# Pacing of the TensorE warm-up matmuls against the first embedding gather on the Pool queue

A Trainium2 kernel in raw Bass, reviewed for correctness before it was run.

## The reference

~~~python
import numpy as np
import jax
import jax.numpy as jnp
def _softmax(x, axis=-1):
    return jax.nn.softmax(x, axis=axis)
def _gelu(x):
    return jax.nn.gelu(x, approximate=True)
def _silu(x):
    return jax.nn.silu(x)
def _sigmoid(x):
    return jax.nn.sigmoid(x)
def _layernorm(x, axis=-1, eps=1e-05):
    m = jnp.mean(x, axis=axis, keepdims=True)
    v = jnp.var(x, axis=axis, keepdims=True)
    return (x - m) / jnp.sqrt(v + eps)
def _scatter_add(tgt, idx, src, axis=0):
    return tgt.at[idx].add(src)
def _segment_sum(src, seg, n):
    return jax.ops.segment_sum(src, seg, n)
kernel_name = 'mk_dlrm_tower_d1_rec_r8_d1eba5'
def setup_inputs(seed: int=0):
    np.random.seed(seed)
    _w = jnp.asarray
    def _rec_inputs():
        import jax
        import jax.numpy as jnp
        _tk = jax.random.key(seed)
        dense_ctx = jax.random.normal(jax.random.fold_in(_tk, 190), (1024, 16), jnp.float32)
        ids = jnp.stack([jax.random.randint(jax.random.fold_in(_tk, 200 + f), (1024,), 0, v, jnp.int32) for f, v in enumerate([125000, 125000, 1250, 1250, 1000, 12500, 1000, 1000, 1000, 1250, 12500, 125000, 1250, 12500, 1250, 1000, 1250, 1250, 125000, 125000, 12500, 1000, 1000, 1250, 12500, 12500, 12500, 1250, 1250, 12500, 1250, 125000, 12500, 1250, 1250, 12500, 1000, 1000, 1250])], axis=1)
        tbl_0 = 0.05 * jax.random.normal(jax.random.fold_in(_tk, 500 + 0), (125000, 32), jnp.float32)
        tbl_1 = 0.05 * jax.random.normal(jax.random.fold_in(_tk, 500 + 1), (125000, 32), jnp.float32)
        tbl_2 = 0.05 * jax.random.normal(jax.random.fold_in(_tk, 500 + 2), (1250, 32), jnp.float32)
        tbl_3 = 0.05 * jax.random.normal(jax.random.fold_in(_tk, 500 + 3), (1250, 32), jnp.float32)
        tbl_4 = 0.05 * jax.random.normal(jax.random.fold_in(_tk, 500 + 4), (1000, 32), jnp.float32)
        tbl_5 = 0.05 * jax.random.normal(jax.random.fold_in(_tk, 500 + 5), (12500, 32), jnp.float32)
        tbl_6 = 0.05 * jax.random.normal(jax.random.fold_in(_tk, 500 + 6), (1000, 32), jnp.float32)
        tbl_7 = 0.05 * jax.random.normal(jax.random.fold_in(_tk, 500 + 7), (1000, 32), jnp.float32)
        tbl_8 = 0.05 * jax.random.normal(jax.random.fold_in(_tk, 500 + 8), (1000, 32), jnp.float32)
        tbl_9 = 0.05 * jax.random.normal(jax.random.fold_in(_tk, 500 + 9), (1250, 32), jnp.float32)
        tbl_10 = 0.05 * jax.random.normal(jax.random.fold_in(_tk, 500 + 10), (12500, 32), jnp.float32)
        tbl_11 = 0.05 * jax.random.normal(jax.random.fold_in(_tk, 500 + 11), (125000, 32), jnp.float32)
        tbl_12 = 0.05 * jax.random.normal(jax.random.fold_in(_tk, 500 + 12), (1250, 32), jnp.float32)
        tbl_13 = 0.05 * jax.random.normal(jax.random.fold_in(_tk, 500 + 13), (12500, 32), jnp.float32)
        tbl_14 = 0.05 * jax.random.normal(jax.random.fold_in(_tk, 500 + 14), (1250, 32), jnp.float32)
        tbl_15 = 0.05 * jax.random.normal(jax.random.fold_in(_tk, 500 + 15), (1000, 32), jnp.float32)
        tbl_16 = 0.05 * jax.random.normal(jax.random.fold_in(_tk, 500 + 16), (1250, 32), jnp.float32)
        tbl_17 = 0.05 * jax.random.normal(jax.random.fold_in(_tk, 500 + 17), (1250, 32), jnp.float32)
        tbl_18 = 0.05 * jax.random.normal(jax.random.fold_in(_tk, 500 + 18), (125000, 32), jnp.float32)
        tbl_19 = 0.05 * jax.random.normal(jax.random.fold_in(_tk, 500 + 19), (125000, 32), jnp.float32)
        tbl_20 = 0.05 * jax.random.normal(jax.random.fold_in(_tk, 500 + 20), (12500, 32), jnp.float32)
        tbl_21 = 0.05 * jax.random.normal(jax.random.fold_in(_tk, 500 + 21), (1000, 32), jnp.float32)
        tbl_22 = 0.05 * jax.random.normal(jax.random.fold_in(_tk, 500 + 22), (1000, 32), jnp.float32)
        tbl_23 = 0.05 * jax.random.normal(jax.random.fold_in(_tk, 500 + 23), (1250, 32), jnp.float32)
        tbl_24 = 0.05 * jax.random.normal(jax.random.fold_in(_tk, 500 + 24), (12500, 32), jnp.float32)
        tbl_25 = 0.05 * jax.random.normal(jax.random.fold_in(_tk, 500 + 25), (12500, 32), jnp.float32)
        tbl_26 = 0.05 * jax.random.normal(jax.random.fold_in(_tk, 500 + 26), (12500, 32), jnp.float32)
        tbl_27 = 0.05 * jax.random.normal(jax.random.fold_in(_tk, 500 + 27), (1250, 32), jnp.float32)
        tbl_28 = 0.05 * jax.random.normal(jax.random.fold_in(_tk, 500 + 28), (1250, 32), jnp.float32)
        tbl_29 = 0.05 * jax.random.normal(jax.random.fold_in(_tk, 500 + 29), (12500, 32), jnp.float32)
        tbl_30 = 0.05 * jax.random.normal(jax.random.fold_in(_tk, 500 + 30), (1250, 32), jnp.float32)
        tbl_31 = 0.05 * jax.random.normal(jax.random.fold_in(_tk, 500 + 31), (125000, 32), jnp.float32)
        tbl_32 = 0.05 * jax.random.normal(jax.random.fold_in(_tk, 500 + 32), (12500, 32), jnp.float32)
        tbl_33 = 0.05 * jax.random.normal(jax.random.fold_in(_tk, 500 + 33), (1250, 32), jnp.float32)
        tbl_34 = 0.05 * jax.random.normal(jax.random.fold_in(_tk, 500 + 34), (1250, 32), jnp.float32)
        tbl_35 = 0.05 * jax.random.normal(jax.random.fold_in(_tk, 500 + 35), (12500, 32), jnp.float32)
        tbl_36 = 0.05 * jax.random.normal(jax.random.fold_in(_tk, 500 + 36), (1000, 32), jnp.float32)
        tbl_37 = 0.05 * jax.random.normal(jax.random.fold_in(_tk, 500 + 37), (1000, 32), jnp.float32)
        tbl_38 = 0.05 * jax.random.normal(jax.random.fold_in(_tk, 500 + 38), (1250, 32), jnp.float32)
        _rk = jax.random.fold_in(_tk, 7)
        W_top1 = 0.0693375 * jax.random.normal(jax.random.fold_in(_tk, 801), (208, 512), jnp.float32)
        W_top2 = 0.0441942 * jax.random.normal(jax.random.fold_in(_tk, 802), (512, 256), jnp.float32)
        W_top3 = 0.0625 * jax.random.normal(jax.random.fold_in(_tk, 803), (256, 1), jnp.float32)
        b_top1 = jnp.zeros((512,), jnp.float32)
        b_top2 = jnp.zeros((256,), jnp.float32)
        return (dense_ctx, ids, tbl_0, tbl_1, tbl_2, tbl_3, tbl_4, tbl_5, tbl_6, tbl_7, tbl_8, tbl_9, tbl_10, tbl_11, tbl_12, tbl_13, tbl_14, tbl_15, tbl_16, tbl_17, tbl_18, tbl_19, tbl_20, tbl_21, tbl_22, tbl_23, tbl_24, tbl_25, tbl_26, tbl_27, tbl_28, tbl_29, tbl_30, tbl_31, tbl_32, tbl_33, tbl_34, tbl_35, tbl_36, tbl_37, tbl_38, W_top1, b_top1, W_top2, b_top2, W_top3)
    dense_ctx, ids, tbl_0, tbl_1, tbl_2, tbl_3, tbl_4, tbl_5, tbl_6, tbl_7, tbl_8, tbl_9, tbl_10, tbl_11, tbl_12, tbl_13, tbl_14, tbl_15, tbl_16, tbl_17, tbl_18, tbl_19, tbl_20, tbl_21, tbl_22, tbl_23, tbl_24, tbl_25, tbl_26, tbl_27, tbl_28, tbl_29, tbl_30, tbl_31, tbl_32, tbl_33, tbl_34, tbl_35, tbl_36, tbl_37, tbl_38, W_top1, b_top1, W_top2, b_top2, W_top3 = _rec_inputs()
    def _L0_rec_setup():
        import jax, jax.numpy as jnp
        import numpy as np
        LAYER_SIZES = (128, 128)
        def _cin_layer(h0, h, W):
            F0, Fi = (h0.shape[1], h.shape[1])
            K = W.shape[1]
            Wr = W.reshape(F0, Fi, K)
            return jnp.einsum('bid,bjd,ijk->bkd', h0, h, Wr)
        key = jax.random.key(seed)
        k1, k2, k3 = jax.random.split(key, 3)
        B, F0, D = (256, 39, 32)
        F1 = LAYER_SIZES[0] // 2
        x = jax.random.normal(k1, (B, F0, D), dtype=jnp.float32)
        W1 = jax.random.normal(k2, (F0 * F0, LAYER_SIZES[0]), dtype=jnp.float32) * 0.05
        W2 = jax.random.normal(k3, (F0 * F1, LAYER_SIZES[1]), dtype=jnp.float32) * 0.05
        return {'x': x, 'W1': W1, 'W2': W2}
    _L0_rec_all = _L0_rec_setup()
    _L0_rec_in = {k: v for k, v in _L0_rec_all.items() if k in ('W1', 'W2')}
    del _L0_rec_all
    return {'dense_ctx': dense_ctx, 'ids': ids, 'tbl_0': tbl_0, 'tbl_1': tbl_1, 'tbl_2': tbl_2, 'tbl_3': tbl_3, 'tbl_4': tbl_4, 'tbl_5': tbl_5, 'tbl_6': tbl_6, 'tbl_7': tbl_7, 'tbl_8': tbl_8, 'tbl_9': tbl_9, 'tbl_10': tbl_10, 'tbl_11': tbl_11, 'tbl_12': tbl_12, 'tbl_13': tbl_13, 'tbl_14': tbl_14, 'tbl_15': tbl_15, 'tbl_16': tbl_16, 'tbl_17': tbl_17, 'tbl_18': tbl_18, 'tbl_19': tbl_19, 'tbl_20': tbl_20, 'tbl_21': tbl_21, 'tbl_22': tbl_22, 'tbl_23': tbl_23, 'tbl_24': tbl_24, 'tbl_25': tbl_25, 'tbl_26': tbl_26, 'tbl_27': tbl_27, 'tbl_28': tbl_28, 'tbl_29': tbl_29, 'tbl_30': tbl_30, 'tbl_31': tbl_31, 'tbl_32': tbl_32, 'tbl_33': tbl_33, 'tbl_34': tbl_34, 'tbl_35': tbl_35, 'tbl_36': tbl_36, 'tbl_37': tbl_37, 'tbl_38': tbl_38, 'W_top1': W_top1, 'b_top1': b_top1, 'W_top2': W_top2, 'b_top2': b_top2, 'W_top3': W_top3, 'L0_rec_W1': _L0_rec_in['W1'], 'L0_rec_W2': _L0_rec_in['W2']}
def reference(dense_ctx, ids, tbl_0, tbl_1, tbl_2, tbl_3, tbl_4, tbl_5, tbl_6, tbl_7, tbl_8, tbl_9, tbl_10, tbl_11, tbl_12, tbl_13, tbl_14, tbl_15, tbl_16, tbl_17, tbl_18, tbl_19, tbl_20, tbl_21, tbl_22, tbl_23, tbl_24, tbl_25, tbl_26, tbl_27, tbl_28, tbl_29, tbl_30, tbl_31, tbl_32, tbl_33, tbl_34, tbl_35, tbl_36, tbl_37, tbl_38, W_top1, b_top1, W_top2, b_top2, W_top3, L0_rec_W1, L0_rec_W2):
    import jax
    import jax.numpy as jnp
    def _L0_rec_ref(x, W1, W2):
        import jax, jax.numpy as jnp
        import numpy as np
        LAYER_SIZES = (128, 128)
        def _cin_layer(h0, h, W):
            F0, Fi = (h0.shape[1], h.shape[1])
            K = W.shape[1]
            Wr = W.reshape(F0, Fi, K)
            return jnp.einsum('bid,bjd,ijk->bkd', h0, h, Wr)
        conv1 = _cin_layer(x, x, W1)
        half = LAYER_SIZES[0] // 2
        hidden1 = conv1[:, :half, :]
        final1 = conv1[:, half:, :]
        conv2 = _cin_layer(x, hidden1, W2)
        final = jnp.concatenate([final1, conv2], axis=1)
        return jnp.sum(final, axis=2)
    e = jnp.stack([tbl_0[ids[:, 0]], tbl_1[ids[:, 1]], tbl_2[ids[:, 2]], tbl_3[ids[:, 3]], tbl_4[ids[:, 4]], tbl_5[ids[:, 5]], tbl_6[ids[:, 6]], tbl_7[ids[:, 7]], tbl_8[ids[:, 8]], tbl_9[ids[:, 9]], tbl_10[ids[:, 10]], tbl_11[ids[:, 11]], tbl_12[ids[:, 12]], tbl_13[ids[:, 13]], tbl_14[ids[:, 14]], tbl_15[ids[:, 15]], tbl_16[ids[:, 16]], tbl_17[ids[:, 17]], tbl_18[ids[:, 18]], tbl_19[ids[:, 19]], tbl_20[ids[:, 20]], tbl_21[ids[:, 21]], tbl_22[ids[:, 22]], tbl_23[ids[:, 23]], tbl_24[ids[:, 24]], tbl_25[ids[:, 25]], tbl_26[ids[:, 26]], tbl_27[ids[:, 27]], tbl_28[ids[:, 28]], tbl_29[ids[:, 29]], tbl_30[ids[:, 30]], tbl_31[ids[:, 31]], tbl_32[ids[:, 32]], tbl_33[ids[:, 33]], tbl_34[ids[:, 34]], tbl_35[ids[:, 35]], tbl_36[ids[:, 36]], tbl_37[ids[:, 37]], tbl_38[ids[:, 38]]], axis=1)
    z = _L0_rec_ref(e, L0_rec_W1, L0_rec_W2)
    z = z.reshape(z.shape[0], -1)
    h = jnp.concatenate([z, dense_ctx], axis=1)
    h = jnp.maximum(h @ W_top1 + b_top1, 0.0)
    h = jnp.maximum(h @ W_top2 + b_top2, 0.0)
    y = h @ W_top3
    return y
_drawn_inputs = setup_inputs
def setup_inputs(seed=0):
    import zlib
    import numpy as np
    out = dict(_drawn_inputs(seed))
    spreads = {'b_top1': (0.0, 0.1), 'b_top2': (0.0, 0.1)}
    factors = {'tbl_0': 4.905,
     'tbl_1': 4.732,
     'tbl_2': 4.813,
     'tbl_3': 4.895,
     'tbl_4': 4.904,
     'tbl_5': 4.576,
     'tbl_6': 4.772,
     'tbl_7': 4.643,
     'tbl_8': 4.739,
     'tbl_9': 4.788,
     'tbl_10': 5.009,
     'tbl_11': 4.558,
     'tbl_12': 4.825,
     'tbl_13': 4.652,
     'tbl_14': 4.351,
     'tbl_15': 4.97,
     'tbl_16': 4.579,
     'tbl_17': 4.671,
     'tbl_18': 4.933,
     'tbl_19': 5.077,
     'tbl_20': 4.946,
     'tbl_21': 4.907,
     'tbl_22': 4.789,
     'tbl_23': 5.068,
     'tbl_24': 4.375,
     'tbl_25': 4.741,
     'tbl_26': 4.801,
     'tbl_27': 4.497,
     'tbl_28': 4.911,
     'tbl_29': 4.67,
     'tbl_30': 4.33,
     'tbl_31': 4.583,
     'tbl_32': 4.905,
     'tbl_33': 4.392,
     'tbl_34': 4.878,
     'tbl_35': 4.853,
     'tbl_36': 5.121,
     'tbl_37': 4.575,
     'tbl_38': 4.634,
     'L0_rec_W2': 5.796}
    for name, (base, spread) in spreads.items():
        noise = np.random.default_rng([zlib.crc32(name.encode()), seed]).standard_normal(out[name].shape)
        drawn = base * np.exp(spread * noise) if base else spread * noise
        out[name] = jnp.asarray(drawn.astype(out[name].dtype))
    for name, factor in factors.items():
        out[name] = (out[name] * factor).astype(out[name].dtype)
    return out
~~~

## The kernel before

This version failed with a semaphore race:

~~~text
SemaphoreRace: PE (I-1531) waits for semaphore $108 s_gath0 >= 512, which can be met by Pool (I-82) (incremented it to 16), Pool (I-85) (incremented it to 32), Pool (I-88) (incremented it to 48), Pool (I-91) (incremented it to 64), Pool (I-94) (incremented it to 80), Pool (I-97) (incremented it to 96), Pool (I-100) (incremented it to 112), Pool (I-103) (incremented it to 128), Pool (I-106) (incremented it to 144), Pool (I-109) (incremented it to 160), Pool (I-112) (incremented it to 176), Pool (I-115) (incremented it to 192), Pool (I-118) (incremented it to 208), Pool (I-121) (incremented it to 224), Pool (I-124) (incremented it to 240), Pool (I-127) (incremented it to 256), Pool (I-130) (incremented it to 272), Pool (I-133) (incremented it to 288), Pool (I-136) (incremented it to 304), Pool (I-139) (incremented it to 320), Pool (I-142) (incremented it to 336), Pool (I-145) (incremented it to 352), Pool (I-148) (incremented it to 368), Pool (I-151) (incremented it to 384), Pool (I-154) (incremented it to 400), Pool (I-157) (incremented it to 416), Pool (I-160) (incremented it to 432), Pool (I-163) (incremented it to 448), Pool (I-166) (incremented it to 464), Pool (I-169) (incremented it to 480), Pool (I-172) (incremented it to 496), Pool (I-175) (incremented it to 512) and also  [cut]
~~~

~~~python
def build(nc, dense_ctx, ids, tables, w1a, w1b, select, ident, w1, w2, wt1, bt1, wt2, bt2, wt3, out):
    from contextlib import ExitStack
    import concourse.bass as bass
    from concourse import mybir
    FP32 = mybir.dt.float32
    BF16 = mybir.dt.bfloat16
    I32 = mybir.dt.int32
    ALU = mybir.AluOpType
    ACT = mybir.ActivationFunctionType
    BATCH, F = ids.shape
    D = tables[0].shape[1]
    NCTX = dense_ctx.shape[1]
    K1 = w1.shape[1]
    HID = K1 // 2
    FIN1 = K1 - HID
    K2 = w2.shape[1]
    M1, M2 = wt2.shape
    ROWS = select.shape[0]
    NP = w1a.shape[1]
    P = 128
    G4 = P // D
    TB = P
    NTB = BATCH // TB
    TILES = TB // G4
    BLK = 8
    QB = TILES // BLK
    HALF = 512
    TH = HALF // P
    NH = BATCH // HALF
    TPH = NTB // NH
    ILO = (F + 1) // 2
    IHI = F - ILO
    THIRD = F // 3
    GPACK = [(0, F, 2 * THIRD), (64, 2 * THIRD, THIRD), (96, THIRD, 0)]
    GROWS = 96 + THIRD
    HXW = HID + F
    FILLS = [(0, 3), (3, 6), (6, 8)]
    NF = len(FILLS)
    NZ = 2 * NP
    BY_B0, BY_B1, SELF, BY_B2 = range(4)
    NG = 4
    Z_OF = [0, 4, 8, 10]
    ROOM = [0, 4, 0, 8]
    ROOM_AFTER = [-1, -2, 1, 0]
    WEIGHTS = [(1, 2), (3, 4), (0,), (5, 6)]
    MC1, MC2 = M1 // P, M2 // P
    NM = 2 + MC1 + MC2 + 1
    WARM = 8
    Z_FREE, MAIN_FREE, A_FREE, PG_FREE = 4, NG, 2, 2 + 2 * NF
    with ExitStack() as ctx:
        def sb(name, shape, dt=FP32):
            return ctx.enter_context(nc.sbuf_tensor(name, shape, dt))
        def pb(name):
            return ctx.enter_context(nc.psum_tensor(name, [P, 512], FP32))
        def sem(name):
            return ctx.enter_context(nc.semaphore(name))
        ids_sb = sb("ids_sb", [P, NTB, F], I32)
        idx = sb("idx", [P, F], I32)
        ident_f = sb("ident_f", [P, P])
        ident_b = sb("ident_b", [P, P], BF16)
        sel = sb("sel", [ROWS, 5 * ROWS], BF16)
        w1s = sb("w1s", [ROWS, NP, HID])
        w2f = sb("w2f", [P, ILO, K2])
        w1f = sb("w1f", [GROWS, THIRD, FIN1])
        wt1c = sb("wt1c", [K2, M1])
        wt1f = sb("wt1f", [FIN1 + NCTX, M1])
        wt2_sb = sb("wt2_sb", [P, MC1, M2])
        wt3_sb = sb("wt3_sb", [P, MC2])
        bt1_sb = sb("bt1_sb", [P, MC1])
        bt2_sb = sb("bt2_sb", [P, MC2])
        ctx_sb = sb("ctx_sb", [P, NTB, NCTX])
        gath = sb("gath", [P, F, D])
        xT = sb("xT", [P, F, TILES])
        resid = sb("resid", [P, BLK, F])
        parts = sb("parts", [P, 2, BLK, ROWS], BF16)
        xs = sb("xs", [ROWS, 2, 2 * HALF], BF16)
        hx = sb("hx", [P, QB, BLK, HXW])
        xblk = sb("xblk", [P, QB, BLK, G4, F])
        opA = sb("opA", [ROWS, 2, 2, 2, HALF])
        z = sb("z", [ROWS, 3 * 4, HALF])
        h_sb = sb("h_sb", [P, HALF])
        pq = sb("pq", [P, ILO, HALF])
        gq = sb("gq", [GROWS, THIRD, HALF])
        f1_sb = sb("f1_sb", [FIN1 + NCTX, HALF])
        rows_sb = sb("rows_sb", [FIN1 + NCTX, BATCH])
        ctxT = rows_sb[FIN1:, :]
        y_sb = rows_sb[0:1, :]
        w1a_sb = pq[0:ROWS, 8, 0:NP * HID].rearrange("p (n k) -> p n k", n=NP)
        w1b_sb = pq[0:ROWS, 9, 0:NP * HID].rearrange("p (n k) -> p n k", n=NP)
        sel_f = pq[0:ROWS, 10:12, :].rearrange("p a n -> p (a n)")[:, 0:5 * ROWS]
        w1f_swap = pq[0:64 + THIRD, 12:14, :].rearrange("p a n -> p (a n)")[:, 0:THIRD * FIN1].rearrange("p (s k) -> p s k", k=FIN1)
        gath_first = pq[:, 14:17, :].rearrange("p a n -> p (a n)")[:, 0:F * D].rearrange("p (f d) -> p f d", d=D)
        r1 = pq[:, 0:MC1, :]
        r2 = pq[:, MC1:MC1 + MC2, :]
        c2_sb = pq[0:K2, MC1 + MC2, :]
        bank_T = pb("bank_T")
        bank_A = [pb("bank_A0"), pb("bank_A1")]
        bank_B = [pb("bank_B0"), pb("bank_B1")]
        bank_H = pb("bank_H")
        bank_G = [pb("bank_G0"), pb("bank_G1")]
        partsT_ps = bank_T[:, :].bitcast(BF16)
        s_ids = sem("s_ids")
        s_sel = sem("s_sel")
        s_ident = sem("s_ident")
        s_w1 = sem("s_w1")
        s_ctx = sem("s_ctx")
        s_wfin = sem("s_wfin")
        s_w1f = sem("s_w1f")
        s_wmlp = sem("s_wmlp")
        s_gath0 = sem("s_gath0")
        s_gath = sem("s_gath")
        s_out = sem("s_out")
        s_const = sem("s_const")
        s_clear = sem("s_clear")
        s_xT = sem("s_xT")
        s_resid = sem("s_resid")
        s_low = sem("s_low")
        s_z = sem("s_z")
        s_idx = sem("s_idx")
        s_issue = sem("s_issue")
        s_high = sem("s_high")
        s_mid = sem("s_mid")
        s_xcopy = sem("s_xcopy")
        s_xs = sem("s_xs")
        s_opA = sem("s_opA")
        s_h = sem("s_h")
        s_hT = sem("s_hT")
        s_pgc = sem("s_pgc")
        s_ctxT = sem("s_ctxT")
        s_fc = sem("s_fc")
        s_ctxps = sem("s_ctxps")
        s_partsT = sem("s_partsT")
        s_A = sem("s_A")
        s_B = sem("s_B")
        s_main = sem("s_main")
        s_ht = sem("s_ht")
        s_pg = sem("s_pg")
        s_fin = sem("s_fin")
        block = ctx.enter_context(nc.Block())
        @block.sync
        def _(sp):
            sp.dma_start(ids_sb[:, :, :], ids.rearrange("(t p) f -> p t f", p=P)).then_inc(s_ids, 16)
            sp.dma_start(ident_f[:, :], ident).then_inc(s_ident, 16)
            sp.dma_start(sel_f[:, :], select).then_inc(s_sel, 16)
            sp.dma_start(w1a_sb[:, :, :], w1a).then_inc(s_w1, 16)
            sp.dma_start(w1b_sb[:, :, :], w1b).then_inc(s_w1, 16)
            sp.dma_start(ctx_sb[:, :, :], dense_ctx.rearrange("(t p) c -> p t c", p=P)).then_inc(s_ctx, 16)
            w2v = w2.rearrange("(i j) m -> j i m", j=HID)
            sp.wait_ge(s_clear, 1)
            sp.dma_start(w2f[0:HID, :, :], w2v[:, 0:ILO, :]).then_inc(s_wfin, 16)
            sp.dma_start(w2f[HID:P, 0:IHI, :], w2v[:, ILO:F, :]).then_inc(s_wfin, 16)
            w1v = w1.rearrange("(c i) k -> c i k", i=F)
            for p0, n, i0 in GPACK:
                sp.dma_start(w1f[p0:p0 + n, :, :], w1v[0:n, i0:i0 + THIRD, HID:K1]).then_inc(s_w1f, 16)
            w1t = w1.rearrange("(i c) k -> c i k", c=F)
            for p0, n, i0 in GPACK[:2]:
                sp.dma_start(w1f_swap[p0:p0 + i0, :, :], w1t[0:i0, i0:i0 + THIRD, HID:K1]).then_inc(s_w1f, 16)
            sp.dma_start(wt1c[:, :], wt1[FIN1:FIN1 + K2, :]).then_inc(s_wmlp, 16)
            sp.dma_start(wt1f[0:FIN1, :], wt1[0:FIN1, :]).then_inc(s_wmlp, 16)
            sp.dma_start(wt1f[FIN1:, :], wt1[FIN1 + K2:, :]).then_inc(s_wmlp, 16)
            sp.dma_start(wt2_sb[:, :, :], wt2.rearrange("(c p) m -> p c m", p=P)).then_inc(s_wmlp, 16)
            with nc.allow_non_contiguous_dma("three small vectors"):
                sp.dma_start(wt3_sb[:, :], wt3.rearrange("(c p) o -> p (c o)", p=P)).then_inc(s_wmlp, 16)
                sp.dma_start(bt1_sb[:, :], bt1.rearrange("(c p) -> p c", p=P)).then_inc(s_wmlp, 16)
                sp.dma_start(bt2_sb[:, :], bt2.rearrange("(c p) -> p c", p=P)).then_inc(s_wmlp, 16)
            sp.wait_ge(s_fc, NM * (NH + 1))
            sp.dma_start(out.rearrange("b o -> o b"), y_sb[:, :]).then_inc(s_out, 16)
            sp.wait_ge(s_out, 16)
        @block.gpsimd
        def _(pool):
            def gather(dst, indices, signal):
                for f in range(F):
                    pool.indirect_dma_start(
                        out=dst[:, f, :], out_offset=None, in_=tables[f],
                        in_offset=bass.IndirectOffsetOnAxis(ap=indices[:, f:f + 1], axis=0)).then_inc(signal, 16)
            pool.wait_ge(s_ids, 16)
            pool.sem_inc(s_issue, 1)
            gather(gath_first, ids_sb[:, 0, :], s_gath0)
            with pool.Fori(1, NTB) as t:
                with pool.If(t > 1):
                    pool.wait_ge(s_xT, t)
                nc.gpsimd.tensor_copy(idx[:, :], ids_sb[:, bass.ds(t, 1), :].rearrange("p a f -> p (a f)")).then_inc(s_idx, 1)
                pool.wait_ge(s_idx, t)
                pool.sem_inc(s_issue, 1)
                gather(gath, idx, s_gath)
        def x_tiles(q):
            return xT[:, :, q * BLK:(q + 1) * BLK].rearrange("p f t -> p t f")
        def part(q, n):
            return parts[:, q % 2, :, n * F:(n + 1) * F]
        @block.vector
        def _(dve):
            dve.wait_ge(s_ident, 16)
            nc.vector.tensor_copy(ident_b[:, :], ident_f[:, :])
            dve.wait_ge(s_sel, 16)
            nc.vector.tensor_copy(sel[:, :], sel_f[:, :])
            dve.wait_ge(s_w1, 32)
            nc.vector.tensor_tensor(w1s[:, :, :], w1a_sb[:, :, :], w1b_sb[:, :, :], ALU.add).then_inc(s_const, 1)
            nc.vector.memset(xblk[:, :, :, :, :], 0.0)
            nc.vector.memset(gq[:, :, :], 0.0)
            nc.vector.memset(w1f[:, :, :], 0.0)
            nc.vector.memset(w2f[HID:P, IHI:ILO, :], 0.0)
            nc.vector.memset(pq[HID:P, IHI:ILO, :], 0.0).then_inc(s_clear, 1)
            dve.wait_ge(s_w1f, 16 * 5)
            for n, (p0, _, i0) in enumerate(GPACK[:2]):
                nc.vector.tensor_tensor(w1f[p0:p0 + i0, :, :], w1f[p0:p0 + i0, :, :], w1f_swap[p0:p0 + i0, :, :],
                                        ALU.add).then_inc(s_const, 1)
            def transpose_tile(src):
                nc.vector.transpose(xT[:, :, :].rearrange("p f t -> p (f t)"),
                                    src.rearrange("p f d -> p (f d)")).then_inc(s_xT, 1)
            def residual(k, q):
                dve.wait_ge(s_high, k + 1)
                if not (isinstance(k, int) and k == 0):
                    dve.wait_ge(s_low, k)
                nc.vector.tensor_tensor(resid[:, :, :], x_tiles(q), part(q, 0), ALU.subtract).then_inc(s_resid, 1)
            def low_part(k, q):
                dve.wait_ge(s_mid, k + 1)
                nc.vector.tensor_tensor(part(q, 2), resid[:, :, :], part(q, 1), ALU.subtract).then_inc(s_low, 1)
            def products(k, q, group):
                a = opA[:, q % 2, :, :, :]
                dve.wait_ge(s_main, NG * k + ROOM_AFTER[group] + MAIN_FREE)
                for h in range(2):
                    if group == SELF:
                        nc.vector.tensor_tensor(z[:, ROOM[group] + h, :], a[:, 0, h, :], a[:, 1, h, :], ALU.mult).then_inc(s_z, 1)
                        continue
                    v = (BY_B0, BY_B1, BY_B2).index(group)
                    dve.wait_ge(s_B, 6 * k + 2 * v + h + 1)
                    for u in range(2):
                        if v == 0:
                            dve.wait_ge(s_opA, 4 * k + A_FREE + 2 * u + h + 1)
                        nc.vector.tensor_tensor(z[:, ROOM[group] + 2 * h + u, :], a[:, u, h, :],
                                                bank_B[h][0:ROWS, :], ALU.mult).then_inc(s_z, 1)
            dve.wait_ge(s_gath0, 16 * F)
            transpose_tile(gath_first)
            for q in range(2):
                dve.wait_ge(s_xT, 1)
                nc.vector.tensor_copy(part(q, 0), x_tiles(q)).then_inc(s_high, 1)
                residual(q, q)
                dve.wait_ge(s_resid, q + 1)
                nc.vector.tensor_copy(part(q, 1), resid[:, :, :]).then_inc(s_mid, 1)
                low_part(q, q)
            def next_tile(t):
                dve.wait_ge(s_xcopy, t * QB + 4)
                dve.wait_ge(s_gath, (t + 1) * (16 * F))
                transpose_tile(gath[:, :, :])
            with dve.Fori(0, NTB) as t:
                for q in range(QB):
                    k = t * QB + q
                    q2 = (q + 2) % QB
                    products(k, q, BY_B0)
                    if q == 2:
                        with dve.If(t > 0):
                            with dve.If(t < NTB - 1):
                                next_tile(t)
                    products(k, q, BY_B1)
                    products(k, q, SELF)
                    if q < 2:
                        residual(k + 2, q2)
                    elif q == 2:
                        with dve.If(t > 0):
                            with dve.If(t < NTB - 1):
                                residual(k + 2, q2)
                        with dve.If(t == 0):
                            next_tile(t)
                    else:
                        with dve.If(t < NTB - 1):
                            residual(k + 2, q2)
                    products(k, q, BY_B2)
                    if q < 2:
                        low_part(k + 2, q2)
                    else:
                        if q == 2:
                            with dve.If(t == 0):
                                residual(k + 2, q2)
                        with dve.If(t < NTB - 1):
                            low_part(k + 2, q2)
        @block.scalar
        def _(act):
            act.sem_inc(s_opA, A_FREE)
            act.sem_inc(s_h, 1)
            act.sem_inc(s_hT, 1)
            act.sem_inc(s_pgc, PG_FREE)
            act.sem_inc(s_fc, NM)
            def copy(dst, src):
                return nc.scalar.activation(dst, src, ACT.Copy)
            def high_part(q):
                copy(part(q, 0), x_tiles(q)).then_inc(s_high, 1)
            def mid_part(k, q):
                act.wait_ge(s_resid, k + 1)
                copy(part(q, 1), resid[:, :, :]).then_inc(s_mid, 1)
            def place_x(q):
                copy(hx[:, q, :, HID:HXW], x_tiles(q))
                for g in range(G4):
                    rows = slice(g * D, (g + 1) * D)
                    last = copy(xblk[rows, q, :, g, :], x_tiles(q)[rows])
                last.then_inc(s_xcopy, 1)
            def copy_parts(k, q):
                act.wait_ge(s_partsT, k + 1)
                copy(xs[:, q % 2, :], partsT_ps[0:ROWS, :]).then_inc(s_xs, 1)
            def copy_A(k, q, u):
                for h in range(2):
                    act.wait_ge(s_A, 4 * k + 2 * u + h + 1)
                    copy(opA[:, q % 2, u, h, :], bank_A[h][0:ROWS, :]).then_inc(s_opA, 1)
            def copy_hidden(k):
                act.wait_ge(s_main, NG * (k + 1) + MAIN_FREE)
                act.wait_ge(s_ht, k + 1)
                copy(h_sb[:, :], bank_H[:, :]).then_inc(s_h, 1)
            def copy_hiddenT(k, q):
                act.wait_ge(s_ht, k + 2)
                copy(hx[:, q, :, 0:HID].rearrange("p (g t) c -> p t g c", g=2),
                     bank_T[:, :].rearrange("p (t g c) -> p t g c", t=TH, g=2)).then_inc(s_hT, 1)
            def copy_pg(k, q, i, j):
                t0, t1 = FILLS[j]
                act.wait_ge(s_pg, NF * (k + 2) + j + 1)
                src = bank_G[(NF * q + j) % 2][:, 0:(t1 - t0) * G4 * F].rearrange("p (t g f) -> p f g t", g=G4, f=F)
                def col(dst):
                    view = dst.rearrange("p f (i g t) -> p f i g t", i=TPH, g=G4)
                    view = view[:, :, bass.ds(i, 1), :, q * BLK + t0:q * BLK + t1]
                    return view.rearrange("p f i g t -> p f (i g) t")
                copy(col(pq[0:HID, :, :]), src[0:HID, 0:ILO])
                copy(col(pq[HID:P, 0:IHI, :]), src[0:HID, ILO:F])
                for p0, n, i0 in GPACK:
                    last = copy(col(gq[p0:p0 + n, :, :]), src[HID:HID + n, i0:i0 + THIRD])
                last.then_inc(s_pgc, 1)
            for n in range(2):
                act.wait_ge(s_ctxps, n + 1)
                copy(ctxT[:, n * 512:(n + 1) * 512], bank_G[n][0:NCTX, :]).then_inc(s_ctxT, 1)
            copy_parts(0, 0)
            copy_A(0, 0, 0)
            copy_A(0, 0, 1)
            act.wait_ge(s_clear, 1)
            place_x(0)
            place_x(1)
            act.wait_ge(s_low, 2)
            with act.Fori(0, NH) as hb:
                with act.Fori(0, TPH) as i:
                    t = hb * TPH + i
                    before = nc.s_assert_within(i - 1, 0, TPH - 1, skip_runtime_bounds_check_because="used where i > 0")
                    for q in range(QB):
                        k = t * QB + q
                        q_1, qn, q2 = (q - 1) % QB, (q + 1) % QB, (q + 2) % QB
                        def finish_before():
                            copy_hidden(k - 1)
                            if q == 0 or q >= 2:
                                copy_pg(k - 2, q2, i if q >= 2 else before, 1)
                            else:
                                with act.If(i > 0):
                                    copy_pg(k - 2, q2, before, 1)
                            copy_hiddenT(k - 1, q_1)
                            if q == 0 or q >= 2:
                                copy_pg(k - 2, q2, i if q >= 2 else before, 2)
                            else:
                                with act.If(i > 0):
                                    copy_pg(k - 2, q2, before, 2)
                        def split_ahead():
                            act.wait_ge(s_partsT, k + 1)
                            high_part(q2)
                        def copy_operands(ahead):
                            copy_A(k + 1, qn, 0)
                            if ahead:
                                mid_part(k + 2, q2)
                            copy_A(k + 1, qn, 1)
                            if ahead:
                                place_x(q2)
                        if q > 0:
                            finish_before()
                        else:
                            with act.If(i > 0):
                                finish_before()
                        if q < 2:
                            split_ahead()
                        elif q == 2:
                            with act.If(t > 0):
                                with act.If(t < NTB - 1):
                                    act.wait_ge(s_xT, t + 2)
                                    split_ahead()
                        else:
                            with act.If(t < NTB - 1):
                                split_ahead()
                        if q > 0:
                            copy_pg(k - 1, q_1, i, 0)
                        else:
                            with act.If(i > 0):
                                copy_pg(k - 1, q_1, before, 0)
                        if q < 2:
                            copy_parts(k + 1, qn)
                            copy_operands(True)
                        elif q == 2:
                            copy_parts(k + 1, qn)
                            copy_A(k + 1, qn, 0)
                            with act.If(t > 0):
                                with act.If(t < NTB - 1):
                                    mid_part(k + 2, q2)
                            copy_A(k + 1, qn, 1)
                            with act.If(t == 0):
                                act.wait_ge(s_xT, 2)
                                split_ahead()
                                mid_part(k + 2, q2)
                            with act.If(t < NTB - 1):
                                place_x(q2)
                        else:
                            with act.If(t < NTB - 1):
                                copy_parts(k + 1, qn)
                                copy_operands(True)
                last = (hb + 1) * (TPH * QB) - 1
                copy_hidden(last)
                copy_pg(last - 1, QB - 2, TPH - 1, 1)
                copy_hiddenT(last, QB - 1)
                copy_pg(last - 1, QB - 2, TPH - 1, 2)
                for j in range(NF):
                    copy_pg(last, QB - 1, TPH - 1, j)
                done = hb * NM
                def fin(n):
                    act.wait_ge(s_fin, done + n + 1)
                    return bank_G[n % 2]
                act.wait_ge(s_ctxT, 2)
                copy(f1_sb[FIN1:, :], ctxT[:, bass.ds(hb * HALF, HALF)])
                b1 = fin(0)
                copy(f1_sb[0:FIN1, 0:HALF // 2], b1[0:FIN1, 0:HALF // 2])
                copy(f1_sb[0:FIN1, HALF // 2:HALF], b1[64:64 + FIN1, 0:HALF // 2]).then_inc(s_fc, 1)
                copy(c2_sb[:, :], fin(1)[0:K2, :]).then_inc(s_fc, 1)
                act.wait_ge(s_wmlp, 16 * 7)
                for c in range(MC1):
                    nc.scalar.activation(r1[:, c, :], fin(2 + c)[:, :], ACT.Relu, bias=bt1_sb[:, c:c + 1]).then_inc(s_fc, 1)
                for c in range(MC2):
                    nc.scalar.activation(r2[:, c, :], fin(2 + MC1 + c)[:, :], ACT.Relu, bias=bt2_sb[:, c:c + 1]).then_inc(s_fc, 1)
                copy(y_sb[:, bass.ds(hb * HALF, HALF)], fin(NM - 1)[0:1, :]).then_inc(s_fc, 1)
        @block.tensor
        def _(pe):
            pe.sem_inc(s_main, MAIN_FREE)
            pe.sem_inc(s_ht, 1)
            pe.sem_inc(s_pg, 2 * NF)
            pe.sem_inc(s_z, Z_FREE)
            def matmul(dst, lhsT, rhs, first=True, last=True):
                return nc.tensor.matmul(dst, lhsT, rhs, start=first, stop=last)
            def transpose_parts(k, q):
                pe.wait_ge(s_low, k + 1)
                pe.wait_ge(s_hT, k)
                for t in range(BLK):
                    last = nc.tensor.transpose(partsT_ps[0:ROWS, t * P:(t + 1) * P], parts[:, q % 2, t, :], ident_b[:, :])
                last.then_inc(s_partsT, 1)
            def operand(n, q, h, bank, signal):
                matmul(bank[h][0:ROWS, :], sel[:, n * ROWS:(n + 1) * ROWS],
                       xs[:, q % 2, h * HALF:(h + 1) * HALF]).then_inc(signal, 1)
            def operand_A(k, q, u):
                if u == 0:
                    pe.wait_ge(s_xs, k + 1)
                for h in range(2):
                    pe.wait_ge(s_opA, 4 * k + 2 * u + h + 1)
                    operand(u, q, h, bank_A, s_A)
            def operand_B(k, q, v):
                for h in range(2):
                    pe.wait_ge(s_z, NZ * k + Z_FREE + (-2, 2, 6)[v] + 2 * h)
                    operand(2 + v, q, h, bank_B, s_B)
            def main(k, group):
                if group == BY_B0:
                    pe.wait_ge(s_h, k + 1)
                count = 2 * len(WEIGHTS[group])
                pe.wait_ge(s_z, NZ * k + Z_FREE + Z_OF[group] + count)
                for u, prod in enumerate(WEIGHTS[group]):
                    for h in range(2):
                        slot = ROOM[group] + len(WEIGHTS[group]) * h + u
                        last = matmul(bank_H[64 * h:64 * h + HID, :], w1s[:, prod, :], z[:, slot, :],
                                      first=group == BY_B0 and u == 0, last=group == BY_B2 and u == 1)
                last.then_inc(s_main, 1)
            def transpose_hidden(k):
                pe.wait_ge(s_h, k + 2)
                with_t = k + 1
                pe.wait_ge(s_xs, with_t + 1)
                for t in range(TH):
                    last = nc.tensor.transpose(bank_T[:, t * P:(t + 1) * P], h_sb[:, t * P:(t + 1) * P], ident_f[:, :])
                last.then_inc(s_ht, 1)
            def fill_pg(k, q, j):
                if j == 0:
                    pe.wait_ge(s_hT, k + 2)
                    pe.wait_ge(s_xcopy, k + 1)
                pe.wait_ge(s_pgc, NF * k + j - 1 + PG_FREE)
                for n, t in enumerate(range(*FILLS[j])):
                    last = matmul(bank_G[(NF * q + j) % 2][0:HXW, n * G4 * F:(n + 1) * G4 * F], hx[:, q, t, :],
                                  xblk[:, q, t, :, :].rearrange("p g f -> p (g f)"))
                last.then_inc(s_pg, 1)
            pe.wait_ge(s_ident, 16)
            pe.wait_ge(s_ctx, 16)
            for n in range(2):
                for t in range(NTB // 2):
                    last = nc.tensor.transpose(bank_G[n][0:NCTX, t * P:(t + 1) * P], ctx_sb[:, n * NTB // 2 + t, :], ident_f[:, :])
                last.then_inc(s_ctxps, 1)
            pe.wait_ge(s_const, 3)
            pe.wait_ge(s_ctxT, 2)
            for f in range(F - WARM, F):
                pe.wait_ge(s_gath0, 16 * (f + 1))
                for _ in range(8 if f == F - WARM else 4):
                    matmul(bank_H[0:ROWS, :], sel[:, 0:ROWS], sel[:, 0:512])
            pe.wait_ge(s_low, 1)
            for t in range(BLK):
                last = nc.tensor.transpose(partsT_ps[0:ROWS, t * P:(t + 1) * P], parts[:, 0, t, :], ident_b[:, :])
            last.then_inc(s_partsT, 1)
            operand_A(0, 0, 0)
            operand_A(0, 0, 1)
            operand_B(0, 0, 0)
            with pe.Fori(0, NH) as hb:
                with pe.Fori(0, TPH) as i:
                    t = hb * TPH + i
                    for q in range(QB):
                        k = t * QB + q
                        q_1, qn, q2 = (q - 1) % QB, (q + 1) % QB, (q + 2) % QB
                        def finish_before():
                            operand_B(k, q, 0)
                            main(k - 1, BY_B2)
                            if q == 0 or q >= 2:
                                fill_pg(k - 2, q2, 1)
                                fill_pg(k - 2, q2, 2)
                            else:
                                with pe.If(i > 0):
                                    fill_pg(k - 2, q2, 1)
                                    fill_pg(k - 2, q2, 2)
                            transpose_hidden(k - 1)
                        if q > 0:
                            finish_before()
                        else:
                            with pe.If(i > 0):
                                finish_before()
                        operand_B(k, q, 1)
                        main(k, BY_B0)
                        if q > 0:
                            fill_pg(k - 1, q_1, 0)
                        else:
                            with pe.If(i > 0):
                                fill_pg(k - 1, q_1, 0)
                        if q < QB - 1:
                            transpose_parts(k + 1, qn)
                        else:
                            with pe.If(t < NTB - 1):
                                transpose_parts(k + 1, qn)
                        operand_B(k, q, 2)
                        main(k, BY_B1)
                        if q < QB - 1:
                            operand_A(k + 1, qn, 0)
                            main(k, SELF)
                            operand_A(k + 1, qn, 1)
                        else:
                            with pe.If(t < NTB - 1):
                                operand_A(k + 1, qn, 0)
                            main(k, SELF)
                            with pe.If(t < NTB - 1):
                                operand_A(k + 1, qn, 1)
                last_k = (hb + 1) * (TPH * QB) - 1
                with pe.If(hb < NH - 1):
                    operand_B(last_k + 1, 0, 0)
                main(last_k, BY_B2)
                fill_pg(last_k - 1, QB - 2, 1)
                fill_pg(last_k - 1, QB - 2, 2)
                pe.wait_ge(s_h, last_k + 2)
                with pe.If(hb < NH - 1):
                    pe.wait_ge(s_xs, last_k + 2)
                for t in range(TH):
                    last = nc.tensor.transpose(bank_T[:, t * P:(t + 1) * P], h_sb[:, t * P:(t + 1) * P], ident_f[:, :])
                last.then_inc(s_ht, 1)
                for j in range(NF):
                    fill_pg(last_k, QB - 1, j)
                done = hb * NM
                pe.wait_ge(s_wfin, 16 * 2)
                pe.wait_ge(s_wmlp, 16 * 7)
                pe.wait_ge(s_pgc, NF * (last_k + 1) + PG_FREE)
                for f in range(THIRD):
                    for h in range(2):
                        last = matmul(bank_G[0][64 * h:64 * h + FIN1, 0:HALF // 2], w1f[:, f, :],
                                      gq[:, f, h * HALF // 2:(h + 1) * HALF // 2], f == 0, f == THIRD - 1)
                last.then_inc(s_fin, 1)
                for f in range(ILO):
                    last = matmul(bank_G[1][:, :], w2f[:, f, :], pq[:, f, :], f == 0, f == ILO - 1)
                last.then_inc(s_fin, 1)
                def copied(n):
                    pe.wait_ge(s_fc, done + NM + n)
                for c in range(MC1):
                    cols = slice(c * P, (c + 1) * P)
                    copied(1 + c)
                    matmul(bank_G[c % 2][:, :], wt1f[:, cols], f1_sb[:, :], True, False)
                    if c == 0:
                        copied(2)
                    matmul(bank_G[c % 2][:, :], wt1c[:, cols], c2_sb[:, :], False, True).then_inc(s_fin, 1)
                for c in range(MC2):
                    n = 2 + MC1 + c
                    for kc in range(MC1):
                        if c == 0:
                            copied(max(3 + kc, n - 1))
                        elif kc == 0:
                            copied(n - 1)
                        last = matmul(bank_G[n % 2][:, :], wt2_sb[:, kc, c * P:(c + 1) * P], r1[:, kc, :], kc == 0, kc == MC1 - 1)
                    last.then_inc(s_fin, 1)
                for kc in range(MC2):
                    copied(max(3 + MC1 + kc, NM - 2))
                    last = matmul(bank_G[(NM - 1) % 2][0:1, :], wt3_sb[:, kc:kc + 1], r2[:, kc, :], kc == 0, kc == MC2 - 1)
                last.then_inc(s_fin, 1)
                pe.wait_ge(s_fc, done + NM + NM)
ROTATIONS = [(0, 0, 0), (19, 9, 29), (17, 0, 21), (4, 14, 28), (7, 3, 16)]
PRODUCTS = [(0, 1), (0, 2), (1, 2), (0, 3), (1, 3), (0, 4), (1, 4)]
def pair_rows(fields):
    seen, direct, swapped = set(), [], []
    for a, b in PRODUCTS:
        for ra, rb in zip(ROTATIONS[a], ROTATIONS[b]):
            distance = min((ra - rb) % fields, (rb - ra) % fields)
            new = distance not in seen
            seen.add(distance)
            for i in range(fields):
                p, q = (i + ra) % fields, (i + rb) % fields
                direct.append(p * fields + q if new else -1)
                swapped.append(q * fields + p if new and distance else -1)
    assert len(seen) == fields // 2 + 1
    return direct, swapped
def kernel(**inputs):
    import numpy as np
    import concourse.bacc as bacc
    from concourse import mybir
    from concourse.bass_utils import run_bass_kernel_spmd
    batch, fields = inputs["ids"].shape
    hidden = inputs["L0_rec_W1"].shape[1] // 2
    rows = 3 * fields
    w1 = np.asarray(inputs["L0_rec_W1"])
    padded = np.concatenate([w1[:, :hidden], np.zeros((1, hidden), w1.dtype)])
    w1a, w1b = (np.ascontiguousarray(padded[np.array(r)].reshape(len(PRODUCTS), rows, hidden).transpose(1, 0, 2))
                for r in pair_rows(fields))
    select = np.zeros((3, fields, 5, 3, fields), np.float32)
    for n, rots in enumerate(ROTATIONS):
        for r, off in enumerate(rots):
            for i in range(fields):
                select[:, (i + off) % fields, n, r, i] = 1.0
    arrays = {"dense_ctx": inputs["dense_ctx"], "ids": inputs["ids"]}
    arrays.update({f"tbl_{f}": inputs[f"tbl_{f}"] for f in range(fields)})
    arrays.update({"w1a": w1a, "w1b": w1b, "select": select.reshape(rows, 5 * rows), "ident": np.eye(128, dtype=np.float32),
                   "w1": w1, "w2": inputs["L0_rec_W2"], "wt1": inputs["W_top1"], "bt1": inputs["b_top1"],
                   "wt2": inputs["W_top2"], "bt2": inputs["b_top2"], "wt3": inputs["W_top3"]})
    nc = bacc.Bacc("TRN2", target_bir_lowering=False, num_devices=1)
    feeds, aps = {}, {}
    for name, a in arrays.items():
        a = np.ascontiguousarray(a)
        feeds[f"in_{name}"] = a
        aps[name] = nc.dram_tensor(f"in_{name}", a.shape, mybir.dt.from_np(a.dtype), kind="ExternalInput").ap()
    out = nc.dram_tensor("out_y", (batch, 1), mybir.dt.float32, kind="ExternalOutput").ap()
    build(nc, aps["dense_ctx"], aps["ids"], [aps[f"tbl_{f}"] for f in range(fields)], aps["w1a"], aps["w1b"],
          aps["select"], aps["ident"], aps["w1"], aps["w2"], aps["wt1"], aps["bt1"], aps["wt2"], aps["bt2"], aps["wt3"], out)
    result = run_bass_kernel_spmd(nc, [feeds], core_ids=[0])
    return result.results[0]["out_y"]
~~~

## The change

The TensorE clock has to be warm when the first batch tile arrives, so dummy matmuls into `bank_H` are spread over the tail of the first embedding gather. The pacing now follows the issue of the last `WARM` gathers instead of their landing. Pool raises `s_issue` by one before each of those gathers, and TensorE waits for successive values of that counter. The gathered data itself stays guarded by the VectorE wait for the full count on `s_gath0`.

~~~diff
--- before.py
+++ after.py
@@ -169,8 +169,10 @@
         @block.gpsimd
         def _(pool):
             def gather(dst, indices, signal):
                 for f in range(F):
+                    if signal is s_gath0 and f >= F - WARM:
+                        pool.sem_inc(s_issue, 1)
                     pool.indirect_dma_start(
                         out=dst[:, f, :], out_offset=None, in_=tables[f],
                         in_offset=bass.IndirectOffsetOnAxis(ap=indices[:, f:f + 1], axis=0)).then_inc(signal, 16)
             pool.wait_ge(s_ids, 16)
@@ -486,9 +488,9 @@
                 last.then_inc(s_ctxps, 1)
             pe.wait_ge(s_const, 3)
             pe.wait_ge(s_ctxT, 2)
             for f in range(F - WARM, F):
-                pe.wait_ge(s_gath0, 16 * (f + 1))
+                pe.wait_ge(s_issue, 2 + f - (F - WARM))
                 for _ in range(8 if f == F - WARM else 4):
                     matmul(bank_H[0:ROWS, :], sel[:, 0:ROWS], sel[:, 0:512])
             pe.wait_ge(s_low, 1)
             for t in range(BLK):
~~~

## The check

The check is the build for the chip, then a run in the instruction-level simulator with its race detector on. The run must end, and the outputs must be finite and agree with the reference within bounds. The ways it can end:

A. it passes
B. a data race: two accesses to the same memory (SBUF, PSUM or DRAM) that nothing orders, a PSUM bank conflict among them
C. a semaphore race: a wait that different increments can meet, or an increment or clear that is not ordered with a wait and can change what the wait sees
D. deadlock or hang: instructions wait on each other for ever, whether the build finds the cycle, the simulator stops, or the run times out
E. NaN or inf turns up in an output or on the way
F. wrong values: finite, but they differ from the reference by more than the check allows
G. a read of memory that was never written or still holds another tile's data, or an access out of bounds
H. the build refuses the kernel: no space, an operand or instruction that the hardware rules do not allow, or a check of the builder such as low-precision accumulation
I. the chip stops the program with an error

## The review, before the run

**The changed wait.** The old wait took partial counts of `s_gath0`, to which 39 DMAs each add 16. Their completions are unordered, so 512 could be met by many subsets. The Trainium skill page "DMA: Bandwidth & Descriptors" says completion is not FIFO per issuing engine.

The new counter is raised only by `pool.sem_inc(s_issue, 1)`, on one sequencer in program order. There is one increment after `s_ids`, then one before each gather with `f >= F - WARM` (f = 31..38). The count is 9 before the Pool loop and 16 after its seven trips.

PE waits for `2 + f - (F - WARM)`, which is 2..9. Each value has exactly one increment that reaches it. The loop's increments (10..16) come later on the same queue and cannot stand in for an earlier one. `signal is s_gath0` is false for the loop's gathers, so they add nothing extra.

**Does anything lose an ordering it needed?** The warm-up reads only `sel`, covered by `pe.wait_ge(s_const, 3)`, and writes only `bank_H`. No gathered byte is read there. The true consumer keeps `dve.wait_ge(s_gath0, 16 * F)`, which is 624 and needs all 39 DMAs. PE takes its next data through `s_low`.

**Deadlock.** Pool waits only for `s_ids` before its ninth increment, so PE cannot starve there. In the loop, Pool's `s_xT >= t` for t >= 2 is met by `next_tile(t-2)`.

**The rest of the kernel, which the earlier stop may have hidden:**
- `gath` and `idx`: the gather for tile 2 waits for `s_xT >= 2`, after tile 1 is transposed. The `s_gath` waits are whole multiples of 624, and the next tile's increments cannot start early.
- `gath_first` lies in `pq` slots 14–16. The other staging uses 8–13 and the memset uses 19. ACT overwrites it only after `s_low >= 2`.
- `xT`: `next_tile` waits for `s_xcopy >= 4t+4`, so all four `place_x` calls and the ACT `high_part` reads before them are done.
- `s_z`: 14 per block plus 4. `operand_B` v=0 waits for 14k+2 and 14k+4, exactly the BY_B2 reads of block k-1.
- `z` rooms: BY_B0 waits for `s_main >= 4k+3` (SELF of k-1 done). SELF waits for 4k+5 (BY_B0 of k done).
- `bank_H`: `main` BY_B0 waits for `s_h >= k+1`. Its `start` replaces the warm-up residue in both 64-row halves before accumulation.
- `bank_T`: parts and hidden transposes alternate through `s_hT` and `s_xs`. The half's end has its own `s_xs >= last_k+2`.
- `bank_G`: fill n waits for `s_pgc >= n+7`, so fill n-2 is copied. Copy n waits for `s_pg >= n+7`. PE drains all copies before the MLP, and `s_fc` (9 per half) guards bank reuse.
- `hx`, `xblk`: `place_x` for k+2 follows `copy_pg(k-2, ..., 2)`, so PE has finished reading that slot.
- `s_high` and `s_mid` change incrementer from DVE to ACT after two counts. `act.wait_ge(s_low, 2)` orders the change. PE's seed of `s_z` precedes the `s_B` that DVE needs before its first increment.
- Output: SP waits for `s_fc >= 27`, which is 9 seeded plus 18.

**Space and initialisation.** The SBUF tensors total about 192 KiB per partition against about 208 usable. Eight PSUM banks are used. The padding rows of `gq` and `w1f`, and slot 19 of `pq` and `w2f`, are zeroed before use.

**Numerics.** The change touches no value that reaches the output. The three bf16 parts keep nearly all of fp32, and the heavy matmuls are fp32. The triangular packing of W1 adds the swapped weights only for off-diagonal blocks.

**Least trusted place.** The handover at the tile boundary (q == 2), where the t == 0 path differs from t > 0 on DVE and ACT. DVE transposes after SELF and takes `residual` after BY_B2, while ACT waits for `s_xT >= 2` after `copy_A`. Traced, neither waits on a later step of the other.

Chances: A 87%, B 3%, C 4%, D 2%, E 0.5%, F 1.5%, G 1%, H 0.5%, I 0.5%.

Forecast: A

## The result

The version passed the check.

## Why

The earlier run decides what was wrong. It stopped on `PE (I-1531) waits for semaphore $108 s_gath0 >= 512`. The value 512 is `16 * (f + 1)` at f = 31, the first warm-up trip. By then up to 39 gathers can be in flight, each adding 16, and any 32 of them reach 512. The wait therefore named no particular set of transfers.

**The new counter.** `s_issue` is raised only by Pool's sequencer, in program order. It goes to 1 after `pool.wait_ge(s_ids, 16)`, then to 2..9 before gathers 31..38. The seven trips of `pool.Fori(1, NTB)` take it to 10..16. PE waits for `2 + f - (F - WARM)`, which is 2..9, and one increment reaches each value. Before its ninth increment Pool waits only for `s_ids`, so Pool cannot starve the warm-up.

Suppose the increments inside `gather` had been left out. Pool would reach 1, then 2 on trip t = 1. On trip t = 2 it would stop at `pool.wait_ge(s_xT, t)`, which needs the second transpose. That transpose follows products that need `s_B` from PE, and PE would still be in the warm-up waiting for 3. That is a deadlock (not run).

**The ordering that was given up.** The old wait's only effect on data would have been to show that gathered rows had landed. The warm-up matmul reads `sel[:, 0:ROWS]` and `sel[:, 0:512]`, ordered by `pe.wait_ge(s_const, 3)`, and no gathered byte. The reader of `gath_first` is VectorE, behind `dve.wait_ge(s_gath0, 16 * F)`. That is 624, the whole sum of 39 increments, so only all of them together meet it. A smaller count there would bring back the ambiguity of the earlier run and could also let VectorE transpose rows that have not landed (not run).

**The other DMA counts are totals too.** `s_w1` is awaited at 32 of 32, `s_w1f` at 80 of 80, `s_wfin` at 32 of 32 and `s_wmlp` at 112 of 112. `s_gath` is awaited at `(t + 1) * (16 * F)`. Tile 2 and later tiles cannot add to it early, because Pool first waits for `s_xT` to show that the previous `gath` tile was transposed.

**`bank_H`.** The warm-up leaves sums in its first 117 partitions. `main` opens BY_B0 with `first=group == BY_B0 and u == 0` for both 64-row halves, so the residue is overwritten, not added to. On a chip, a missing start flag would have added the residue to the first hidden block (not run).

**The tile handover at q == 2.** With t == 0, VectorE runs `next_tile(t)` after SELF and `residual` after BY_B2. ScalarE waits for `s_xT >= 2` only after both `copy_A` calls. `next_tile` needs `s_xcopy >= t * QB + 4`, which ScalarE's `place_x` at q == 1 has already supplied. Neither engine waits on a later step of the other.

The evidence does not settle how far the earlier run got, so it says nothing of the code beyond the stop. Only the pass does. Nor does any run show whether the warm-up still saves time.

## On a chip

The simulator pass does not show that the PE clock is warm when the first real matmul starts. The skill page "TensorE: Matmul & The Clock Gate" gives an idle window of about 3.4 µs, and the last warm-up group now waits only for the increment that Pool makes just before it issues the last gather, while the real work still waits for all gathers to land and for `s_low`. No chip timing is shown, and a cold clock would cost speed, not correct values.

## The review in hindsight

The review forecast a pass and was right. The deciding step was to separate what the old wait did for pacing from what it did for data: "The warm-up reads only `sel`", while "The true consumer keeps `dve.wait_ge(s_gath0, 16 * F)`, which is 624 and needs all 39 DMAs". Together with the count "PE waits for `2 + f - (F - WARM)`, which is 2..9", this closed the semaphore race and the starvation question.

It also went on through the counts of `s_z`, `s_main`, `s_pg` and `s_pgc`, because a run that stops on one race does not vouch for the rest. Those counts agree with the code when worked again.

One thin spot: it showed that the new counts suffice but tried no slip on them, so the text does not say how much depends on the eight added increments. Leaving them out would have deadlocked Pool and PE. That does not weaken the forecast.

## What to carry to other kernels

When several DMAs in flight add to one semaphore, wait only for the total; a partial count does not say which transfers have landed, and the race detector reported it here. If a wait only paces an engine, move it to a counter that one sequencer raises in program order, and count every value waited for against the increment that reaches it. Before removing a wait on landed data, find the real reader of that data and check that its own wait covers every transfer.
